# A change to a kernel

A Trainium2 kernel in raw Bass for eight cores. Each change is traced through the code before it is run; then its result is given, and at the end why.

## The inputs

From the reference program:

~~~python
kernel_name = 'mk_sandwich_d1_jaxref_1024_e43c6b'
def setup_inputs(seed: int = 0):
    np.random.seed(seed)
    _w = jnp.asarray
    def _L0_attn_setup():
        import jax, jax.numpy as jnp
        import numpy as np
        B, T, C, NH = (32, 512, 1024, 16)
        DH = C // NH
        def _rope_tables(seq_len, dim):
            inv = 1.0 / 10000.0 ** (np.arange(0, dim, 2, dtype=np.float32) / dim)
            freqs = np.arange(seq_len, dtype=np.float32)[:, None] * inv[None, :]
            return (jnp.asarray(np.cos(freqs)), jnp.asarray(np.sin(freqs)))
        def _apply_rope(x, cos, sin):
            b, t, h, d = x.shape
            d2 = d // 2
            xv = x.reshape(b, t, h, d2, 2)
            x0, x1 = (xv[..., 0], xv[..., 1])
            c = cos[None, :t, None, :]
            s = sin[None, :t, None, :]
            o0 = x0 * c - x1 * s
            o1 = x0 * s + x1 * c
            return jnp.stack([o0, o1], axis=-1).reshape(b, t, h, d)
        key = jax.random.key(seed)
        ks = jax.random.split(key, 5)
        scale = 0.02
        return {'x': jax.random.normal(ks[0], (B, T, C), dtype=jnp.float32), 'Wq': jax.random.normal(ks[1], (C, C), dtype=jnp.float32) * scale, 'Wk': jax.random.normal(ks[2], (C, C), dtype=jnp.float32) * scale, 'Wv': jax.random.normal(ks[3], (C, C), dtype=jnp.float32) * scale, 'Wo': jax.random.normal(ks[4], (C, C), dtype=jnp.float32) * scale}
    _L0_attn_in = _L0_attn_setup()
    def _L0_ffn_setup():
        import jax, jax.numpy as jnp
        import numpy as np
        B, N, D = (4, 2048, 1024)
        SPARSITY = 0.01
        key = jax.random.key(seed)
        k1, k2, k3 = jax.random.split(key, 3)
        x = jax.random.normal(k1, (B, N, D), dtype=jnp.float32)
        spatial = jax.random.normal(k2, (D, D), dtype=jnp.float32) * 0.02
        freq = jnp.fft.fft(spatial, axis=-1)
        k = int(D * SPARSITY)
        mag = jnp.abs(freq)
        kth = jax.lax.top_k(mag, k)[0][:, -1:]
        w_sparse = jnp.where(mag >= kth, freq, 0.0 + 0j)
        bias = jax.random.normal(k3, (D,), dtype=jnp.float32) * 0.01
        return {'x': x, 'w_freq_real': jnp.real(w_sparse).astype(jnp.float32), 'w_freq_imag': jnp.imag(w_sparse).astype(jnp.float32), 'bias': bias}
    _L0_ffn_in = _L0_ffn_setup()
    _d = {
        "L0_attn_x": _L0_attn_in["x"],
        "L0_attn_Wq": _L0_attn_in["Wq"],
        "L0_attn_Wk": _L0_attn_in["Wk"],
        "L0_attn_Wv": _L0_attn_in["Wv"],
        "L0_attn_Wo": _L0_attn_in["Wo"],
        "L0_ffn_w_freq_real": _L0_ffn_in["w_freq_real"],
        "L0_ffn_w_freq_imag": _L0_ffn_in["w_freq_imag"],
        "L0_ffn_bias": _L0_ffn_in["bias"],
    }
    _x0 = _d["L0_attn_x"]
    _d["L0_attn_x"] = jax.random.normal(jax.random.fold_in(jax.random.key(seed), 1), (8, 2048, 1024), dtype=_x0.dtype)
    del _x0
    return _d
~~~

## The kernel

This version passes the check below. Parts that the changes do not touch are left out, as marked.

~~~python
import numpy as np
import ml_dtypes
import concourse.bass as bass
import concourse.mybir as mybir
from concourse.bass_utils import run_bass_kernel_spmd
from contextlib import ExitStack
F32, BF16 = mybir.dt.float32, mybir.dt.bfloat16
AF, ALU = mybir.ActivationFunctionType, mybir.AluOpType
bfd = ml_dtypes.bfloat16
T, D, NH, DH = 2048, 1024, 16, 64
NT = T // 128
NC = D // 128
# ... lines 13 to 17 left out
NB = 4
NX = 3
HS = NT // 2
def host_constants():
# ... lines 22 to 32 left out
    cosTt = np.ascontiguousarray(cosT.reshape(NT, 128, 32).transpose(1, 0, 2).reshape(128, NT * 32))
    sgn = np.concatenate([-sinT, sinT], axis=1)
    sinTt = np.ascontiguousarray(sgn.reshape(NT, 128, 64).transpose(1, 0, 2).reshape(128, NT * 64))
# ... lines 36 to 40 left out
def mirrored(W):
    i = np.arange(513); m = (D - i) % D
    G = np.stack([W[i][:, i].T, W[m][:, i].T, W[m][:, m].T, W[i][:, m].T])
# ... lines 44 to 51 left out
def build():
    nc = bass.Bass("TRN2", target_bir_lowering=False)
    H = lambda n, shp, dt=F32, kind="ExternalInput": nc.dram_tensor(n, shp, dt, kind=kind).ap()
    x_h = H("x", [T, D])
    wq_h = H("wqpt", [D, D]); wk_h = H("wkpt", [D, D])
    wv_h = H("wvt", [D, D]); wo_h = H("wot", [D, D])
    ct_h = H("ct", [128, 2052], BF16); st_h = H("st", [128, 2048], BF16); crow_h = H("crow", [1, 513], BF16)
    wm_h = [H("wrm", [128, 8192]), H("wim", [128, 8192])]
    wd_h = [H("wrd", [128, 16]), H("wid", [128, 16])]
    wo1_h = [H("wro", [1, 2052]), H("wio", [1, 2052])]
    bias_h = H("biasrow", [1, D])
    cosT_h = H("cost", [128, NT * 32]); sinT_h = H("sint", [128, NT * 64])
# ... lines 64 to 68 left out
    sb = lambda n, shp, dt=BF16: E(nc.sbuf_tensor(n, shp, dt))
    U0 = sb("U0", [128, 16384])
    U1 = sb("U1", [128, 16384])
    U2 = sb("U2", [128, 24576])
    Msb = sb("Msb", [128, 8192])
    W0 = sb("W0", [128, 8192])
    W1 = sb("W1", [128, 8192])
    xs = sb("xs", [128, NB * 1024], F32)
    x1g = sb("x1g", [128, NX * 1024], F32)
    hr = sb("hr", [128, 2 * NB * 1024])
    rec = sb("rec", [128, QG], F32)
    bst = sb("bst", [128, NSL * 12], F32)
    mv = sb("mv", [128, NSL * 2], F32)
    vv = sb("vv", [128, NSL], F32)
    rstd = sb("rstd", [128, NSL], F32)
# ... lines 84 to 98 stand in the diff
    d_hT = [S(f"d_hT{i}") for i in range(NB)]
    d_rT = [S(f"d_rT{i}") for i in range(NB)]
# ... lines 101 to 113 stand in the diff
    g_var, g_rstd, g_nmr, g_h2, g_out = S("g_var"), S("g_rstd"), S("g_nmr"), S("g_h2"), S("g_out")
    g_c4 = S("g_c4")
    hs, rop = hr[:, 0:4096], hr[:, 4096:8192]
    early = x1g[:].bitcast(BF16)
# ... lines 118 to 142 stand in the diff
    PT = xs[:].bitcast(BF16)[:, 4096:8192]
    pss_of = lambda i: (ps0, ps1)[i % 2]
    pv_of = lambda h: (ps2[:, 0:512], ps2[:, 512:1024])[h % 2]
    OT = [W0[:, 0:4096], W0[:, 4096:8192]]
    LASTQ = NQG - 1
    N14 = NT - 2
    late = U1[:].bitcast(F32)
    x1l = lambda n: slot(x1g, n, NX) if n < NT - 1 else late[:, 0:1024]
    h2s_of = lambda n: slot(h2s, n, 2) if n < N14 else U1[:, 4096 + 1024 * (n - N14):5120 + 1024 * (n - N14)]
    h2T_of = lambda n: slot(h2T, n, 2) if n < N14 else U1[:, 6144 + 1024 * (n - N14):7168 + 1024 * (n - N14)]
    xr_of = lambda n: slot(xs, n, 2) if n < N14 else slot(xs, n, NB)
    y4_of = lambda tc: late[:, 4096 + 1024 * tc:5120 + 1024 * tc]
    ps_tail = lambda qg, tc: ps3 if qg < LASTQ else (ps0, ps1, ps2, ps3)[tc]
    def ln_of(which, n):
        qg, tc = n // TCQ, n % TCQ
        if qg < LASTQ:
            k = {2: (0, 2, 5, 8), 3: (1, 3, 6, 9), 4: (4, 7, 10, 11)}[which][tc]
        else:
            k = {2: (0, 1, 3, 5), 3: (2, 4, 6, 7), 4: (8, 9, 10, 11)}[which][tc]
        return NT + 12 * qg + k
    sl1 = lambda t, n: t[:, n % NSL:n % NSL + 1]
# ... lines 164 to 188 stand in the diff
            if g + NB < NT:
                xload1(g + NB)
        def to_rT(r, U, g):
            e.wait_ge(v_rope, r + 1)
            e.dma_start(out=U[:].rearrange("p (c t) -> p c t", t=T)[:, :, 128 * g:128 * g + 128],
                        in_=slot(rop, r, NB).rearrange("p (c j) -> p c j", j=128),
                        transpose=True).then_inc(d_rT[r % NB], 16)
        for g in range(NB):
            xload1(g)
        for g in range(NT):
# ... lines 199 to 212 stand in the diff
            if n >= 2:
                e.wait_ge(t_ff, n - 1)
            e.dma_start(out=h2T_of(n).rearrange("p (c t) -> p c t", t=128),
                        in_=h2s_of(n).rearrange("p (c j) -> p c j", j=128),
                        transpose=True).then_inc(d_h2T[n % 2], 16)
            if n + 2 < N14:
                xload2(n + 2)
        def store(n):
            e.wait_ge(g_out, n + 1)
            e.dma_start(out=out_t[n], in_=x1l(n)).then_inc(d_out[n % NX], 16)
        for qg in range(LASTQ):
# ... lines 224 to 235 left out
            e.wait_ge(a_h2, tc + 1)
            e.dma_start(out=h2T_of(n + tc).rearrange("p (c t) -> p c t", t=128),
                        in_=h2s_of(n + tc).rearrange("p (c j) -> p c j", j=128),
                        transpose=True).then_inc(d_h2L[tc], 16)
        for tc in range(TCQ):
            e.wait_ge(v_last, tc + 1)
            e.dma_start(out=out_t[n + tc], in_=x1l(n + tc)).then_inc(d_out[(n + tc) % NX], 16)
        for i in range(NX):
# ... lines 244 to 273 stand in the diff
                e.wait_ge(g_const, 1)
            m = mv[:, 2 * (n % NSL):2 * (n % NSL) + 2]
            e.tensor_scalar(sl1(vv, n), m[:, 1:2], EPS, None, ALU.add).then_inc(g_var, 1)
            e.wait_ge(g_var, n + 1)
# ... lines 278 to 293 stand in the diff
            if h == 0:
                for i in range(NB):
                    e.wait_ge(d_rT[i], 16 * (NB + qg + 1))
            if hc >= NB:
                e.wait_ge(t_sc, HS * (hc - NB + 1))
            e.tensor_copy(qz[r0:r0 + 64, QG * (hc % NB):QG * (hc % NB) + QG],
                          U0[r0:r0 + 64, T * (h // 2) + QG * qg:T * (h // 2) + QG * qg + QG]).then_inc(g_qz, 1)
            e.wait_ge(g_qz, hc + 1)
        def after_oproj(n):
            qg, tc = n // TCQ, n % TCQ
            ln_scale(ln_of(2, n))
# ... lines 305 to 310 stand in the diff
                            ALU.mult, ALU.add).then_inc(g_h2, 1)
            e.wait_ge(g_h2, n + 1)
        def after_ffn(n):
            qg, tc = n // TCQ, n % TCQ
            m = ln_of(4, n)
            ln_scale(m)
            e.wait_ge(g_nmr, m + 1)
            e.wait_ge(v_fin, n + 1)
            e.tensor_scalar(x1l(n), x1l(n), sl1(nmr, ln_of(2, n)), sl1(nmr, m),
                            ALU.add, ALU.add).then_inc(g_out, 1)
            e.wait_ge(g_out, n + 1)
# ... lines 322 to 339 stand in the diff
                    elif h == 3:
                        after_oproj(n + 1)
                    elif h == 5:
                        after_ffn(n)
                    elif h == 7:
                        after_oproj(n + 2)
                    elif h == 9:
                        after_ffn(n + 1)
                    elif h == 11:
                        after_oproj(n + 3)
                    elif h == 13:
                        after_ffn(n + 2)
                    elif h == 15:
                        after_ffn(n + 3)
        def last_shift(n):
            e.wait_ge(g_nmr, ln_of(4, n) + 1)
            e.tensor_tensor(sl1(csum, n), sl1(nmr, ln_of(2, n)), sl1(nmr, ln_of(4, n)), ALU.add).then_inc(g_c4, 1)
        n = TCQ * LASTQ
        for k in range(8):
            ln_scale(NT + 12 * LASTQ + k)
        for tc in range(TCQ):
            ln_scale(ln_of(4, n + tc))
# ... lines 362 to 381 stand in the diff
        def statA(i, b, m):
            if m == 1:
# ... lines 384 to 390 stand in the diff
        last_movA = lambda i: Crow if i in (0, 3) else None
        def statB(i, b, m):
            if m == 1:
                return lambda kc: Ct[:, 513 * kc + 512:513 * kc + 513]
            if i < 2:
                return lambda kc: Ct[:, 513 * kc + 128 * b:513 * kc + 128 * b + 128]
            return lambda kc: St[:, 512 * kc + 128 * b:512 * kc + 128 * b + 128]
        def last_statB(i, b, m):
            return Crow[:, 512:513] if m == 1 else Crow[:, 128 * b:128 * b + 128]
        movB = lambda i, kc: X_v[i][:, 512 * kc:512 * kc + 512]
        colB = lambda i, kc: X_c[i][:, kc:kc + 1]
# ... lines 402 to 444 stand in the diff
                e.wait_ge(a_vev, NT - 3 + g)
            else:
                e.wait_ge(v_rope, g - 3)
            proj(ps_of(g), g, W1).then_inc(t_kp, 1)
        e.wait_ge(d_wq, 16)
        for g in range(NT):
            e.wait_ge(v_rope, NT + g - 3)
            proj(ps_of(g), g, W0).then_inc(t_qp, 1)
        NI = NQG * NH * HS
        def scores(i):
            hc, j = i // HS, i % HS
            h = hc % NH
# ... lines 457 to 463 stand in the diff
                        e.wait_ge(d_rT[k], 16 * (NT // NB))
                e.wait_ge(v_rope, NT + 13 + i)
            else:
                e.wait_ge(a_exp, i - 1)
            ps = pss_of(i)
            for k in range(2):
                kt = 2 * j + k
                ins = e.matmul(ps[:, 512 * k:512 * k + 512],
                               U1[:, T * (h // 2) + 128 * kt:T * (h // 2) + 128 * kt + 128],
                               qz[:, QG * (hc % NB):QG * (hc % NB) + QG], start=True, stop=True)
            ins.then_inc(t_sc, 1)
        def values(i):
# ... lines 476 to 478 left out
            if j == 0:
                if hc >= 2:
                    e.wait_ge(v_ot, hc - 1)
                elif hc == 0:
                    e.wait_ge(a_vev, NT)
                    e.wait_ge(v_rope, NT + 15)
            e.wait_ge(a_exp, i + 1)
            for k in range(2):
                kt = 2 * j + k
                o = 1536 * kt + 192 * (h // 2) + 64 * (h % 2)
                ins = e.matmul(pv, U2[:, o:o + 128], PT[:, 1024 * (i % NB) + 512 * k:1024 * (i % NB) + 512 * k + 512],
                               start=(kt == 0), stop=(kt == NT - 1))
            ins.then_inc(t_pv, 1)
        def oproj_part(n, m):
            qg, tc = n // TCQ, n % TCQ
            ps, ng, kc = ps_tail(qg, tc), m // NC, m % NC
            if m == 0:
                if tc == 0:
                    e.wait_ge(v_ot, NH * (qg + 1))
                    if qg == 0:
                        e.wait_ge(d_wo, 16)
                        e.wait_ge(v_rope, 2 * NT)
                if qg == LASTQ:
                    if tc == 0:
                        e.wait_ge(a_exp, NI)
                    elif tc == 3:
                        e.wait_ge(v_fin, TCQ * LASTQ)
                elif tc == 0 and qg > 0:
                    e.wait_ge(v_fin, n)
                elif tc == 1:
                    e.wait_ge(v_x1, n)
                elif tc >= 2:
                    e.wait_ge(v_fin, n - 1)
            ins = e.matmul(ps[:, 512 * ng:512 * ng + 512],
                           OT[qg % 2][:, QG * kc + 128 * tc:QG * kc + 128 * tc + 128],
                           W1[:, 1024 * kc + 512 * ng:1024 * kc + 512 * ng + 512],
                           start=(kc == 0), stop=(kc == NC - 1))
            if m == 15:
                ins.then_inc(t_op, 1)
        def ffn_part(n, m):
            qg, tc = n // TCQ, n % TCQ
            ps, ng, kc = ps_tail(qg, tc), m // (NC + 1), m % (NC + 1)
            if m == 0:
                if qg < LASTQ:
                    e.wait_ge(d_h2T[n % 2], 16 * (n // 2 + 1))
                else:
                    e.wait_ge(d_h2L[tc], 16)
# ... lines 526 to 532 stand in the diff
                    e.wait_ge(v_x1, n + 2)
                else:
                    e.wait_ge(v_x1, n + 1)
            half = ps[:, 512 * ng:512 * ng + 512]
            if kc < NC:
                ins = e.matmul(half, h2T_of(n)[:, 128 * kc:128 * kc + 128],
                               Msb[:, 1024 * kc + 512 * ng:1024 * kc + 512 * ng + 512],
                               start=(kc == 0), stop=False)
            else:
                ins = e.matmul(half, onesb, biasb[0:1, 512 * ng:512 * ng + 512],
                               start=False, stop=True)
            if m == 17:
# ... lines 545 to 550 stand in the diff
            if phase % 8 in (0, 1, 3, 5):
                for m in range(16 * u // 12, 16 * (u + 1) // 12):
                    oproj_part(n, m)
            else:
                for m in range(18 * u // 12, 18 * (u + 1) // 12):
                    ffn_part(n, m)
        scores(0); scores(1)
# ... lines 558 to 563 left out
            behind(i)
        n = TCQ * LASTQ
        for tc in range(TCQ):
            for m in range(16):
                oproj_part(n + tc, m)
        for tc in range(TCQ):
            for m in range(18):
# ... lines 571 to 606 stand in the diff
                e.wait_ge(g_nmr, n - NSL + 1)
            e.bn_stats(b[:, 0:6], src[:, 0:512])
            e.bn_stats(b[:, 6:12], src[:, 512:1024]).then_inc(v_st, 1)
            e.wait_ge(v_st, n + 1)
            e.bn_aggr(mv[:, 2 * (n % NSL):2 * (n % NSL) + 2], b).then_inc(v_mv, 1)
        def ln_hoist(g):
            e.wait_ge(d_x[g % NB], 16 * (g // NB + 1))
            ln_stats(g, slot(xs, g, NB))
        def rope(r, ps_view, out_tile, g, done):
            ct = cosb[:, 32 * g:32 * g + 32].rearrange("p (a b) -> p a b", a=1).to_broadcast((128, 32, 32))
            st = sinb[:, 64 * g:64 * g + 64].rearrange("p (a two b) -> p a two b", a=1, two=2)
# ... lines 618 to 620 left out
            s4 = rsc.rearrange("p (h two j) -> p h two j", two=2, j=32)
# ... lines 622 to 624 left out
            e.tensor_tensor(out_tile, out_tile, rsc, ALU.add).then_inc(done, 1)
        def rope_of(r, ps, g):
            if r >= NB:
                e.wait_ge(d_rT[r % NB], 16 * (r // NB))
            if r >= 1:
                e.wait_ge(v_rope, r)
            rope(r, ps, slot(rop, r, NB), g, v_rope)
        for g in range(NT):
            ln_hoist(g)
        e.wait_ge(d_tab, 32)
        for g in range(NT):
            e.wait_ge(t_kp, g + 1)
            rope_of(g, ps_of(g), g)
# ... lines 638 to 643 stand in the diff
            o, l = 64 * (h % 2), 64 * (1 - h % 2)
# ... lines 645 to 650 stand in the diff
                            rec[o:o + 64, :], ALU.mult).then_inc(v_ot, 1)
        def after_oproj(n):
            qg, tc = n // TCQ, n % TCQ
            m = ln_of(2, n)
            e.wait_ge(t_op, n + 1)
            ln_stats(m, ps_tail(qg, tc))
# ... lines 657 to 662 stand in the diff
            e.wait_ge(v_x1, n + 1)
            ln_stats(ln_of(3, n), x1l(n))
        def after_ffn(n):
            qg, tc = n // TCQ, n % TCQ
            m = ln_of(4, n)
            e.wait_ge(t_ff, n + 1)
            ln_stats(m, ps_tail(qg, tc))
            e.wait_ge(g_rstd, m + 1)
            e.wait_ge(g_h2, n + 1)
            e.scalar_tensor_tensor(x1l(n), ps_tail(qg, tc), sl1(rstd, m), x1l(n),
                                   ALU.mult, ALU.add).then_inc(v_fin, 1)
        for qg in range(NQG):
# ... lines 675 to 680 stand in the diff
                    elif h == 3:
                        after_oproj(n + 1)
                    elif h == 5:
                        after_ffn(n)
                    elif h == 7:
                        after_oproj(n + 2)
                    elif h == 9:
                        after_ffn(n + 1)
                    elif h == 11:
                        after_oproj(n + 3)
                    elif h == 13:
                        after_ffn(n + 2)
                    elif h == 15:
# ... lines 694 to 698 left out
        def last_residual(tc):
            m = ln_of(2, n + tc)
            if tc < 2:
                e.wait_ge(d_xr[tc], 16 * (NT // 2 - 1))
# ... lines 703 to 707 left out
            e.scalar_tensor_tensor(x1l(n + tc), ps_tail(LASTQ, tc), sl1(rstd, m), xr_of(n + tc),
                                   ALU.mult, ALU.add).then_inc(v_x1, 1)
# ... lines 710 to 714 left out
        def last_sum(tc):
            e.wait_ge(a_y4, tc + 1)
            e.tensor_tensor(x1l(n + tc), x1l(n + tc), y4_of(tc), ALU.add).then_inc(v_last, 1)
# ... lines 718 to 721 left out
        last_stats2(3)
        last_residual(2); last_residual(3)
        last_stats4(0); last_stats4(1)
        last_sum(0)
        last_stats4(2)
        last_sum(1)
        last_stats4(3)
# ... lines 729 to 759 stand in the diff
                         scale=sl1(rstd, g)).then_inc(a_h, 1)
        for g in range(3):
            h_apply(g)
        for g in range(NT):
            if g + 3 < NT:
# ... lines 765 to 775 stand in the diff
            e.wait_ge(g_nmr, m + 1)
            if tc < 2:
                e.wait_ge(d_h2T[tc], 16 * (NT // 2 - 2))
            e.activation(h2s_of(n + tc), x1l(n + tc), AF.Identity, bias=sl1(nmr, m),
                         scale=sl1(rstd, m)).then_inc(a_h2, 1)
        for tc in range(TCQ):
            e.wait_ge(g_c4, tc + 1)
# ... lines 783 to 786 left out
def make_inmaps(ins):
# ... lines 788 to 790 left out
    wrm, wrd, wro = mirrored(ins["L0_ffn_w_freq_real"])
    wim, wid, wio = mirrored(ins["L0_ffn_w_freq_imag"])
    base = dict(
        wqpt=np.ascontiguousarray(ins["L0_attn_Wq"][f].T[phi]),
        wkpt=np.ascontiguousarray(ins["L0_attn_Wk"][f].T[phi]),
        wvt=np.ascontiguousarray(ins["L0_attn_Wv"].T[phi]),
        wot=np.ascontiguousarray(ins["L0_attn_Wo"].T[:, phi]),
        ct=ct, st=st, crow=crow, wrm=wrm, wim=wim, wrd=wrd, wid=wid, wro=wro, wio=wio,
        biasrow=np.ascontiguousarray(ins["L0_ffn_bias"][phi].reshape(1, D)),
        cost=cosTt, sint=sinTt, ones128=ones128)
    x = ins["L0_attn_x"]
    return [dict(base, x=np.ascontiguousarray(x[b][:, phi])) for b in range(x.shape[0])]
_CACHE = {}
def kernel(L0_attn_x, L0_attn_Wq, L0_attn_Wk, L0_attn_Wv, L0_attn_Wo,
           L0_ffn_w_freq_real, L0_ffn_w_freq_imag, L0_ffn_bias):
    ins = dict(L0_attn_x=np.asarray(L0_attn_x), L0_attn_Wq=np.asarray(L0_attn_Wq),
# ... lines 807 to 814 left out
    in_maps = make_inmaps(ins)
# ... lines 816 to 818 left out
~~~

## The check

Each version is built for the chip and then run in the instruction-level simulator with its race detector on. The run must end, and the outputs must be finite and agree with the reference within bounds. A version can fail by a data race, a semaphore race, a deadlock, NaN or inf, wrong values, a read of memory that it has not written, or a refusal by the build. The simulator fills memory that was never written with NaN and refuses most reads of bytes that still belong to an earlier tile.

## Change 1, to the kernel above

~~~diff
--- before.py
+++ after.py
@@ -84,15 +84,17 @@
     nmr = sb("nmr", [128, NSL], F32)
     mhalf = sb("mhalf", [128, 1], F32)
     csum = sb("csum", [128, NSL], F32)
+    ccol = sb("ccol", [128, 16], F32)
     psA = E(nc.psum_tensor("psA", [128, 2048], F32))
     psB = E(nc.psum_tensor("psB", [128, 2048], F32))
     ps0, ps1 = psA[:, 0:1024], psA[:, 1024:2048]
     ps2, ps3 = psB[:, 0:1024], psB[:, 1024:2048]
     S = lambda n: E(nc.semaphore(n))
     d_tab, d_ones = S("d_tab"), S("d_ones")
-    d_p0t, d_wedge = S("d_p0t"), S("d_wedge")
-    d_wm = [[S(f"d_wr{i}") for i in range(4)], [S(f"d_wi{i}") for i in range(4)]]
-    d_wk, d_wv, d_wq, d_wo, d_bias = S("d_wk"), S("d_wv"), S("d_wq"), S("d_wo"), S("d_bias")
+    d_p0t, d_wedge = S("d_p0t"), [S("d_wedge0"), S("d_wedge1")]
+    d_wm = [S("d_wm0"), S("d_wm1")]
+    d_wv = [S("d_wv0"), S("d_wv1")]
+    d_wk, d_wq, d_wo, d_bias = S("d_wk"), S("d_wq"), S("d_wo"), S("d_bias")
     d_x = [S(f"d_x{i}") for i in range(NB)]
     d_xr = [S("d_xr0"), S("d_xr1")]
     d_xl = [S("d_xl0"), S("d_xl1")]
@@ -101,13 +103,13 @@
     d_h2T = [S("d_h2T0"), S("d_h2T1")]
     d_h2L = [S(f"d_h2L{i}") for i in range(TCQ)]
     d_out = [S(f"d_out{i}") for i in range(NX)]
-    t_xa, t_mb, t_vp, t_kp, t_qp = S("t_xa"), S("t_mb"), S("t_vp"), S("t_kp"), S("t_qp")
+    t_m, t_vp, t_kp, t_qp = S("t_m"), S("t_vp"), S("t_kp"), S("t_qp")
     t_sc, t_pv, t_op, t_ff = S("t_sc"), S("t_pv"), S("t_op"), S("t_ff")
     v_half, v_fold, v_pq = S("v_half"), S("v_fold"), S("v_pq")
     v_st, v_mv = S("v_st"), S("v_mv")
     v_rs, v_rope = S("v_rs"), S("v_rope")
     v_rc, v_ot, v_x1, v_fin, v_last = S("v_rc"), S("v_ot"), S("v_x1"), S("v_fin"), S("v_last")
-    a_xa, a_ab = S("a_xa"), S("a_ab")
+    a_m = S("a_m")
     a_h, a_vev, a_exp = S("a_h"), S("a_vev"), S("a_exp")
     a_h2, a_y4 = S("a_h2"), S("a_y4")
     g_m, g_const, g_qz = S("g_m"), S("g_const"), S("g_qz")
@@ -118,25 +120,28 @@
     rsc, cosb, sinb = early[:, 0:1024], early[:, 1024:1536], early[:, 1536:2560]
     qz, biasb, onesb = hr[:, 0:2048], hr[0:1, 2048:3072], hr[0:1, 3072:3200]
     h2s, h2T = hr[:, 4096:6144], hr[:, 6144:8192]
-    Wm = [U1[:].bitcast(F32), U2[:, 0:16384].bitcast(F32)]
-    tabC, tabS = U2[:, 16384:20480], U2[:, 20480:24576]
+    Wm = [xs[:, 0:2048], x1g[:, 0:2048]]
+    tabC, tabS = hr[:, 4096:8192], W0[:, 4096:8192]
     Ct, Crow = tabC[:, 0:2052], tabC[0:1, 2056:2569]
     St = tabS[:, 0:2048]
-    F_v = [U0[:, 2048 * i:2048 * i + 2048] for i in range(4)]
-    X_v = [U0[:, 8192 + 2048 * i:8192 + 2048 * i + 2048] for i in range(4)]
+    F_v = [Msb[:, 2048 * i:2048 * i + 2048] for i in range(4)]
+    X_v = [W1[:, 2048 * i:2048 * i + 2048] for i in range(4)]
     Fd_v = [tabC[:, 3200:3204], tabC[:, 3204:3208]]
-    Fo_ee, Fo_oe = tabS[0:1, 2048:2561], tabS[0:1, 2564:3076]
+    Fo = [tabS[0:1, 2048:2561], tabS[0:1, 2564:3076]]
     X_c = {0: tabC[:, 3208:3212], 3: tabC[:, 3212:3216]}
     X1e, X2e = tabS[0:1, 3080:3593], tabC[0:1, 2576:3088]
-    Wd = [rsc[:, 0:32].bitcast(F32), rsc[:, 32:64].bitcast(F32)]
-    scr = hr[:].bitcast(F32)
-    Wo1 = [Msb[0:1, 0:4104].bitcast(F32), scr[0:1, 2044:4096]]
-    ab_s = [scr[:, 0:513], scr[:, 520:1032]]
-    p_s, r_s = scr[:, 1040:1553], scr[:, 1560:2073]
-    q_s, t_s = scr[:, 2080:2592], scr[:, 2600:3112]
-    ae_s, be_s = scr[0:1, 3120:3633], scr[0:1, 520:1032]
-    PSX = [psA[:, 0:513], psA[:, 1024:1536], psA[:, 1536:2048], psB[:, 0:513]]
-    PSe = [psB[0:1, 1024:1537], psA[0:1, 1024:1536]]
+    Wd = [x1g[:, 2100:2116], x1g[:, 2116:2132]]
+    Wo1 = x1g[0:1, 0:2052]
+    quarter = lambda nb, k: ((x1g, xs)[nb % 2])[:, 512 * k:512 * k + 512] if k < 4 else \
+        x1g[:, 2048 + 512 * (nb % 2):2560 + 512 * (nb % 2)]
+    edge_q = [quarter(0, 0)[0:1], quarter(0, 1)[0:1]]
+    psG = [psB[:, 1024:1536], psB[:, 1536:2048]]
+    SIZES = [5, 4, 4, 5] * 4 + [3, 5, 4] + [5, 4, 5, 4] * 4 + [3, 5, 5]
+    FIRST = [sum(SIZES[:k]) for k in range(len(SIZES) + 1)]
+    NPA, NPIECE = 19, len(SIZES)
+    M_START = 12
+    def units_by(i):
+        return max(0, min(FIRST[-1], 5 * (i - M_START + 1) // 3))
     slot = lambda t, i, n: t[:, 1024 * (i % n):1024 * (i % n) + 1024]
     ps_of = lambda g: (ps0, ps1, ps2, ps3)[g % 4]
     Vp = U2[:].rearrange("p (g c w j) -> p g c w j", c=NC, w=3, j=64)
@@ -164,25 +169,12 @@
     blk = E(nc.Block())
     @blk.sync
     def _(e):
-        for w in range(2):
-            e.dma_start(out=Wd[w], in_=wd_h[w][:]).then_inc(d_wedge, 16)
-            e.dma_start(out=Wo1[w], in_=wo1_h[w][:]).then_inc(d_wedge, 16)
-        for db in range(4):
-            for w in range(2):
-                e.dma_start(out=Wm[w][:, 2048 * db:2048 * db + 2048],
-                            in_=wm_h[w][:, 2048 * db:2048 * db + 2048]).then_inc(d_wm[w][db], 16)
-            if db == 0:
-                e.dma_start(out=Ct, in_=ct_h[:]).then_inc(d_p0t, 16)
-                e.dma_start(out=St, in_=st_h[:]).then_inc(d_p0t, 16)
-                e.dma_start(out=Crow, in_=crow_h[:]).then_inc(d_p0t, 16)
         def xload1(g):
             if g >= NB:
                 e.wait_ge(a_h, g - NB + 1)
             e.dma_start(out=slot(xs, g, NB), in_=x_t[g]).then_inc(d_x[g % NB], 16)
         def to_hT(g):
             e.wait_ge(a_h, g + 1)
-            if g == 0:
-                e.wait_ge(t_mb, 5)
             e.dma_start(out=U0[:].rearrange("p (c t) -> p c t", t=T)[:, :, 128 * g:128 * g + 128],
                         in_=slot(hs, g, NB).rearrange("p (c j) -> p c j", j=128),
                         transpose=True).then_inc(d_hT[g % NB], 16)
@@ -199,14 +191,32 @@
             to_hT(g)
         for g in range(NT):
             to_rT(g, U1, g)
+            if g == 0:
+                e.wait_ge(a_h, NT)
+                e.dma_start(out=Wm[0], in_=wm_h[0][:, 0:2048]).then_inc(d_wm[0], 16)
         def xload2(n):
-            if n == 0:
-                e.wait_ge(a_h, NT)
             if n >= 2:
                 e.wait_ge(v_x1, n - 1)
             e.dma_start(out=slot(xs, n, 2), in_=x_t[n]).then_inc(d_xr[n % 2], 16)
         for g in range(NT):
             to_rT(NT + g, U0, g)
+        for i in range(NB):
+            e.wait_ge(d_rT[i], 16 * (2 * NT // NB))
+        e.dma_start(out=Wd[0], in_=wd_h[0][:]).then_inc(d_wedge[0], 16)
+        e.dma_start(out=Wd[1], in_=wd_h[1][:]).then_inc(d_wedge[0], 16)
+        e.dma_start(out=Wo1, in_=wo1_h[0][:]).then_inc(d_wedge[0], 16)
+        e.dma_start(out=Ct, in_=ct_h[:]).then_inc(d_p0t, 16)
+        e.dma_start(out=St, in_=st_h[:]).then_inc(d_p0t, 16)
+        e.dma_start(out=Crow, in_=crow_h[:]).then_inc(d_p0t, 16)
+        e.wait_ge(v_fold, 3)
+        e.dma_start(out=Wo1, in_=wo1_h[1][:]).then_inc(d_wedge[1], 16)
+        for b in range(1, 8):
+            if b == 1:
+                e.wait_ge(v_fold, 4 + 2)
+            else:
+                e.wait_ge(v_fold, 4 + 2 * (b - 1))
+            e.dma_start(out=Wm[b % 2], in_=wm_h[b % 2][:, 2048 * (b // 2):2048 * (b // 2) + 2048]).then_inc(d_wm[b % 2], 16)
+        e.wait_ge(g_m, 16)
         xload2(0); xload2(1)
         def to_h2T(n):
             e.wait_ge(g_h2, n + 1)
@@ -244,30 +254,13 @@
             e.wait_ge(d_out[i], 16 * ((NT - 1 - i) // NX + 1))
     @blk.gpsimd
     def _(e):
-        e.dma_start(out=cosb[:], in_=cosT_h[:]).then_inc(d_tab, 16)
-        e.dma_start(out=sinb[:], in_=sinT_h[:]).then_inc(d_tab, 16)
         def wload(dst, src, sem):
             e.dma_start(out=dst.rearrange("p (r c) -> p r c", c=1024),
                         in_=src.rearrange("(r p) c -> p r c", p=128)).then_inc(sem, 16)
         e.memset(mhalf[:], -0.5).then_inc(g_const, 1)
-        e.wait_ge(d_wm[1][3], 16)
-        wload(W0[:], wv_h, d_wv)
-        e.wait_ge(d_wv, 16)
-        wload(W1[:], wk_h, d_wk)
-        for nb in range(4):
-            up, dn = 1024 * nb, 1024 * (4 + nb)
-            e.wait_ge(v_pq, 4 * nb + 4)
-            e.tensor_tensor(Msb[:, up:up + 512], p_s[:, 0:512], q_s, ALU.add).then_inc(g_m, 1)
-            e.tensor_tensor(Msb[:, up + 513:up + 1024], p_s[:, 1:512], q_s[:, 1:512], ALU.subtract).then_inc(g_m, 1)
-            e.tensor_copy(Msb[:, up + 512:up + 513], p_s[:, 512:513]).then_inc(g_m, 1)
-            e.tensor_tensor(Msb[:, dn:dn + 512], r_s[:, 0:512], t_s, ALU.subtract).then_inc(g_m, 1)
-            e.tensor_tensor(Msb[:, dn + 513:dn + 1024], r_s[:, 1:512], t_s[:, 1:512], ALU.add).then_inc(g_m, 1)
-            e.tensor_copy(Msb[:, dn + 512:dn + 513], r_s[:, 512:513]).then_inc(g_m, 1)
-        e.wait_ge(a_ab, 10)
-        e.wait_ge(g_m, 24)
-        e.tensor_tensor(Msb[0:1, 4096:4608], ae_s[:, 0:512], be_s, ALU.subtract).then_inc(g_m, 1)
-        e.tensor_tensor(Msb[0:1, 4609:5120], ae_s[:, 1:512], be_s[:, 1:512], ALU.add).then_inc(g_m, 1)
-        e.tensor_copy(Msb[0:1, 4608:4609], ae_s[:, 512:513]).then_inc(g_m, 1)
+        for k in range(2):
+            e.dma_start(out=W0[:].rearrange("p (r c) -> p r c", c=1024)[:, :, 512 * k:512 * k + 512],
+                        in_=wv_h.rearrange("(r p) c -> p r c", p=128)[:, :, 512 * k:512 * k + 512]).then_inc(d_wv[k], 16)
         def ln_scale(n):
             e.wait_ge(v_mv, n + 1)
             if n == 0:
@@ -278,16 +271,15 @@
             e.tensor_tensor(sl1(rstd, n), sl1(vv, n), mhalf[:], ALU.pow).then_inc(g_rstd, 1)
             e.wait_ge(g_rstd, n + 1)
             e.tensor_scalar(sl1(nmr, n), m[:, 0:1], sl1(rstd, n), -1.0, ALU.mult, ALU.mult).then_inc(g_nmr, 1)
-        for g in range(4):
+        for g in range(NT):
             ln_scale(g)
-        e.wait_ge(t_mb, 5)
-        e.memset(Vp[:, :, :, 1, :], 1.0).then_inc(g_const, 1)
-        for g in range(4, NT):
-            ln_scale(g)
+            e.memset(Vp[:, g, :, 1, :], 1.0).then_inc(g_const, 1)
+            if g == 3:
+                wload(W1[:], wk_h, d_wk)
+                e.dma_start(out=cosb[:], in_=cosT_h[:]).then_inc(d_tab, 16)
+                e.dma_start(out=sinb[:], in_=sinT_h[:]).then_inc(d_tab, 16)
         e.wait_ge(t_vp, NT)
         wload(W0[:], wq_h, d_wq)
-        e.wait_ge(t_kp, NT)
-        wload(W1[:], wo_h, d_wo)
         def q_half(hc):
             qg, h = hc // NH, hc % NH
             r0 = 64 * (h % 2)
@@ -305,6 +297,8 @@
             m = ln_of(3, n)
             ln_scale(m)
             e.wait_ge(g_nmr, m + 1)
+            if n == 0:
+                e.wait_ge(t_m, NPIECE)
             if n >= 2:
                 e.wait_ge(d_h2T[n % 2], 16 * (n // 2))
             e.tensor_scalar(h2s_of(n), x1l(n), sl1(rstd, m), sl1(nmr, m),
@@ -322,18 +316,47 @@
         for i in range(NB):
             e.wait_ge(d_hT[i], 16 * (NT // NB))
         e.wait_ge(g_nmr, NT)
+        e.wait_ge(g_const, NT + 1)
         for i in range(NB):
             zero = 64 * (1 - i % 2)
             e.memset(qz[zero:zero + 64, QG * i:QG * i + QG], 0.0).then_inc(g_const, 1)
-            e.wait_ge(g_const, i + 3)
+            e.wait_ge(g_const, NT + i + 2)
         e.dma_start(out=onesb, in_=ones_h[:]).then_inc(d_ones, 16)
         e.dma_start(out=biasb, in_=bias_h[:]).then_inc(d_bias, 16)
+        def m_rows(nb):
+            r, q, t, p = quarter(nb, 0), quarter(nb, 1), quarter(nb, 3), quarter(nb, 4)
+            up, dn = 1024 * nb, 1024 * (4 + nb)
+            e.wait_ge(v_pq, 4 * nb + 4)
+            e.tensor_tensor(Msb[:, up:up + 512], p, q, ALU.add).then_inc(g_m, 1)
+            e.tensor_tensor(Msb[:, up + 513:up + 1024], p[:, 1:512], q[:, 1:512], ALU.subtract).then_inc(g_m, 1)
+            e.tensor_tensor(Msb[:, dn:dn + 512], r, t, ALU.subtract).then_inc(g_m, 1)
+            e.tensor_tensor(Msb[:, dn + 513:dn + 1024], r[:, 1:512], t[:, 1:512], ALU.add).then_inc(g_m, 1)
+            e.wait_ge(g_m, 4 * nb + 4)
+        def m_edges():
+            mcol = Msb[:].rearrange("p (r c) -> p r c", c=1024)
+            pa, pd = [ccol[:, 4 * k:4 * k + 4].rearrange("p (r c) -> p r c", c=1) for k in range(2)]
+            e.wait_ge(a_m, NPIECE)
+            e.tensor_tensor(mcol[:, 0:4, 512:513], pa, pd, ALU.add).then_inc(g_m, 1)
+            e.tensor_tensor(mcol[:, 4:8, 512:513], pa, pd, ALU.subtract).then_inc(g_m, 1)
+            e.wait_ge(g_m, 18)
+            ae, be = edge_q
+            e.tensor_tensor(Msb[0:1, 4096:4608], ae, be, ALU.subtract).then_inc(g_m, 1)
+            e.tensor_tensor(Msb[0:1, 4609:5120], ae[:, 1:512], be[:, 1:512], ALU.add).then_inc(g_m, 1)
+            e.tensor_copy(Msb[0:1, 4608:4609], ccol[0:1, 8:9]).then_inc(g_m, 1)
+            e.wait_ge(g_m, 21)
+            e.wait_ge(t_m, NPIECE)
+            wload(W1[:], wo_h, d_wo)
         q_half(0); q_half(1); q_half(2)
         for qg in range(NQG):
             n = TCQ * (qg - 1)
             for h in range(NH):
                 if NH * qg + h + 3 < NH * NQG:
                     q_half(NH * qg + h + 3)
+                if qg == 0:
+                    if h in (8, 10, 11, 12):
+                        m_rows((8, 10, 11, 12).index(h))
+                    elif h == 13:
+                        m_edges()
                 if qg > 0:
                     if h == 1:
                         after_oproj(n)
@@ -362,20 +385,21 @@
             last_shift(n + tc)
     @blk.tensor
     def _(e):
-        def product(i, b, m, stat, mov, last_stat, last_mov, col):
-            ps = PSX[i] if m == 128 else PSe[i]
-            rows = stat(i, b, m)
+        def product_part(ps, i, b, m, stage, j):
+            stat, mov, last_stat, last_mov, col = stage
             last = last_mov(i)
-            for kc in range(4):
-                ins = e.matmul(ps[:, 0:512], rows(kc), mov(i, kc), start=(kc == 0), stop=(kc == 3 and last is None))
+            rows = 128 if m == 128 else 1
+            if j < 4:
+                return e.matmul(ps[0:rows, 0:512], stat(i, b, m)(j), mov(i, j), start=(j == 0),
+                                stop=(j == 3 and last is None))
+            return e.matmul(ps[0:rows, 0:512], last_stat(i, b, m), last[:, 0:512], start=False, stop=True)
+        def product_column(out, i, b, m, stage):
+            stat, mov, last_stat, last_mov, col = stage
+            last = last_mov(i)
+            for j in range(4):
+                ins = e.matmul(out, stat(i, b, m)(j), col(i, j), start=(j == 0), stop=(j == 3 and last is None))
             if last is not None:
-                ins = e.matmul(ps[:, 0:512], last_stat(i, b, m), last[:, 0:512], start=False, stop=True)
-            if i in (0, 3):
-                for kc in range(4):
-                    ins = e.matmul(ps[:, 512:513], rows(kc), col(i, kc), start=(kc == 0),
-                                   stop=(kc == 3 and last is None))
-                if last is not None:
-                    ins = e.matmul(ps[:, 512:513], last_stat(i, b, m), last[:, 512:513], start=False, stop=True)
+                ins = e.matmul(out, last_stat(i, b, m), last[:, 512:513], start=False, stop=True)
             return ins
         ctc = lambda kc: Ct[:, 513 * kc:513 * kc + 512]
         stc = lambda kc: St[:, 512 * kc:512 * kc + 512]
@@ -384,7 +408,7 @@
                 return lambda kc: Fd_v[i][:, kc:kc + 1]
             return lambda kc: F_v[i][:, 512 * kc + 128 * b:512 * kc + 128 * b + 128]
         def last_statA(i, b, m):
-            f = Fo_ee if i == 0 else Fo_oe
+            f = Fo[0] if i == 0 else Fo[1]
             return f[:, 512:513] if m == 1 else f[:, 128 * b:128 * b + 128]
         movA = lambda i, kc: ctc(kc) if i in (0, 3) else stc(kc)
         colA = lambda i, kc: Ct[:, 513 * kc + 512:513 * kc + 513]
@@ -402,43 +426,63 @@
         last_movB = lambda i: (X1e, X2e)[i] if i < 2 else None
         A = (statA, movA, last_statA, last_movA, colA)
         B = (statB, movB, last_statB, last_movB, colB)
-        e.wait_ge(d_p0t, 48)
-        for db in range(4):
-            e.wait_ge(v_fold, 4 + 4 * (db + 1))
-            for i in range(4):
-                if db > 0:
-                    e.wait_ge(a_xa, 4 * (db - 1) + i + 1)
-                product(i, db, 128, *A).then_inc(t_xa, 1)
-        e.wait_ge(a_xa, 14)
-        product(0, 4, 1, *A).then_inc(t_xa, 1)
-        product(1, 4, 1, *A).then_inc(t_xa, 1)
-        e.wait_ge(a_xa, 18)
-        for nb in range(4):
-            if nb > 0:
-                e.wait_ge(a_ab, 2 * nb)
-                e.wait_ge(v_pq, 4 * nb)
-            for i in range(4):
-                ins = product(i, nb, 128, *B)
-            ins.then_inc(t_mb, 1)
-        e.wait_ge(a_ab, 8)
-        e.wait_ge(v_pq, 16)
-        product(0, 4, 1, *B)
-        product(1, 4, 1, *B).then_inc(t_mb, 1)
-        def proj(ps, g, W):
+        def m_part(u):
+            k = sum(1 for f in FIRST[1:] if f <= u)
+            j, ps = u - FIRST[k], psG[k % 2]
+            if j == 0:
+                if k >= 2:
+                    e.wait_ge(a_m, k - 1)
+                if k == 0:
+                    e.wait_ge(d_p0t, 48)
+                    e.wait_ge(v_rope, 2 * NT)
+                if k < 16 and k % 4 == 0:
+                    e.wait_ge(v_fold, 4 + 4 * (k // 4 + 1))
+                if k == NPA:
+                    e.wait_ge(a_m, NPA)
+            if k < 16:
+                ins = product_part(ps, k % 4, k // 4, 128, A, j)
+            elif k == 16:
+                if j > 0:
+                    return
+                for db in range(4):
+                    product_column(ps[:, db:db + 1], 0, db, 128, A)
+                    product_column(ps[:, 4 + db:5 + db], 3, db, 128, A)
+                product_column(ps[0:1, 8:9], 0, 4, 1, A).then_inc(t_m, 1)
+                return
+            elif k < NPA:
+                ins = product_part(ps, k - 17, 4, 1, A, j)
+            elif k < NPA + 16:
+                ins = product_part(ps, (0, 3, 1, 2)[(k - NPA) % 4], (k - NPA) // 4, 128, B, j)
+            elif k == NPA + 16:
+                if j > 0:
+                    return
+                for nb in range(4):
+                    product_column(ps[:, nb:nb + 1], 0, nb, 128, B)
+                    product_column(ps[:, 4 + nb:5 + nb], 3, nb, 128, B)
+                product_column(ps[0:1, 8:9], 0, 4, 1, B).then_inc(t_m, 1)
+                return
+            else:
+                ins = product_part(ps, k - NPA - 17, 4, 1, B, j)
+            if j == SIZES[k] - 1:
+                ins.then_inc(t_m, 1)
+        def proj(ps, g, W, landed=None):
             for ng in range(2):
+                if landed is not None:
+                    e.wait_ge(landed[ng], 16)
                 for kc in range(NC):
                     ins = e.matmul(ps[:, 512 * ng:512 * ng + 512],
                                    U0[:, T * kc + 128 * g:T * kc + 128 * g + 128],
                                    W[:, 1024 * kc + 512 * ng:1024 * kc + 512 * ng + 512],
                                    start=(kc == 0), stop=(kc == NC - 1))
             return ins
-        e.wait_ge(a_ab, 10)
-        e.wait_ge(d_wv, 16)
         for g in range(NT):
             e.wait_ge(d_hT[g % NB], 16 * (g // NB + 1))
             if g >= 4:
                 e.wait_ge(a_vev, g - 3)
-            proj(ps_of(g), g, W0).then_inc(t_vp, 1)
+            if g == 0:
+                proj(ps_of(g), g, W0, d_wv).then_inc(t_vp, 1)
+            else:
+                proj(ps_of(g), g, W0).then_inc(t_vp, 1)
         e.wait_ge(d_wk, 16)
         for g in range(NT):
             if g < 4:
@@ -457,7 +501,7 @@
             if j == 0:
                 e.wait_ge(g_qz, hc + 1)
                 if hc == 0:
-                    e.wait_ge(g_const, NB + 2)
+                    e.wait_ge(g_const, NT + NB + 1)
             if i < 2:
                 if i == 0:
                     for k in range(NB):
@@ -526,7 +570,7 @@
                 if n == 0:
                     e.wait_ge(d_bias, 16)
                     e.wait_ge(d_ones, 16)
-                    e.wait_ge(g_m, 27)
+                    e.wait_ge(g_m, 21)
                 if tc == 3 and qg < LASTQ:
                     e.wait_ge(v_fin, n)
                 elif qg < LASTQ:
@@ -545,6 +589,9 @@
                 ins.then_inc(t_ff, 1)
         def behind(s):
             phase, u = (s - 136) // 16, (s - 136) % 16
+            if s < 128:
+                for m in range(units_by(s - 1), units_by(s)):
+                    m_part(m)
             if s < 136 or u >= 12:
                 return
             n = TCQ * (phase // 8) + (0, 1, 0, 2, 1, 3, 2, 3)[phase % 8]
@@ -571,36 +618,6 @@
                 ffn_part(n + tc, m)
     @blk.vector
     def _(e):
-        e.wait_ge(d_wedge, 64)
-        for w in range(2):
-            op = (ALU.add, ALU.subtract)[w]
-            e.tensor_tensor(Wd[w][:, 0:8], Wd[w][:, 0:8], Wd[w][:, 8:16], op).then_inc(v_half, 1)
-            e.tensor_tensor(Wo1[w][:, 0:1026], Wo1[w][:, 0:1026], Wo1[w][:, 1026:2052], op).then_inc(v_half, 1)
-        e.wait_ge(v_half, 4)
-        e.tensor_tensor(Fd_v[0], Wd[0][:, 0:4], Wd[0][:, 4:8], ALU.add).then_inc(v_fold, 1)
-        e.tensor_tensor(Fd_v[1], Wd[1][:, 0:4], Wd[1][:, 4:8], ALU.add).then_inc(v_fold, 1)
-        e.tensor_tensor(Fo_ee, Wo1[0][:, 0:513], Wo1[0][:, 513:1026], ALU.add).then_inc(v_fold, 1)
-        e.tensor_tensor(Fo_oe, Wo1[1][:, 0:512], Wo1[1][:, 513:1025], ALU.subtract).then_inc(v_fold, 1)
-        for db in range(4):
-            for w in range(2):
-                blk_w = Wm[w][:, 2048 * db:2048 * db + 2048]
-                e.wait_ge(d_wm[w][db], 16)
-                e.tensor_tensor(blk_w[:, 0:1024], blk_w[:, 0:1024], blk_w[:, 1024:2048],
-                                (ALU.add, ALU.subtract)[w]).then_inc(v_half, 1)
-                e.wait_ge(v_half, 4 + 2 * db + w + 1)
-                for i, op in (((0, ALU.add), (2, ALU.subtract)), ((1, ALU.add), (3, ALU.subtract)))[w]:
-                    e.tensor_tensor(F_v[i].rearrange("p (k d) -> p k d", d=512)[:, :, 128 * db:128 * db + 128],
-                                    blk_w[:, 0:512].rearrange("p (k d) -> p k d", d=128),
-                                    blk_w[:, 512:1024].rearrange("p (k d) -> p k d", d=128), op).then_inc(v_fold, 1)
-        for nb in range(4):
-            e.wait_ge(t_mb, nb + 1)
-            e.wait_ge(a_ab, 2 * nb + 2)
-            if nb > 0:
-                e.wait_ge(g_m, 6 * nb)
-            e.tensor_tensor(p_s, ab_s[0], PSX[3], ALU.add).then_inc(v_pq, 1)
-            e.tensor_tensor(r_s, ab_s[0], PSX[3], ALU.subtract).then_inc(v_pq, 1)
-            e.tensor_tensor(q_s, PSX[2], ab_s[1], ALU.subtract).then_inc(v_pq, 1)
-            e.tensor_tensor(t_s, PSX[2], ab_s[1], ALU.add).then_inc(v_pq, 1)
         def ln_stats(n, src):
             b = bst[:, 12 * (n % NSL):12 * (n % NSL) + 12]
             if n >= NSL:
@@ -638,6 +655,46 @@
         for g in range(NT):
             e.wait_ge(t_qp, g + 1)
             rope_of(NT + g, ps_of(g), g)
+        def edge_fold(w):
+            op = (ALU.add, ALU.subtract)[w]
+            e.wait_ge(d_wedge[w], (48, 16)[w])
+            if w == 0:
+                e.tensor_tensor(Wd[0][:, 0:8], Wd[0][:, 0:8], Wd[0][:, 8:16], ALU.add)
+                e.tensor_tensor(Wd[1][:, 0:8], Wd[1][:, 0:8], Wd[1][:, 8:16], ALU.subtract)
+            e.tensor_tensor(Wo1[:, 0:1026], Wo1[:, 0:1026], Wo1[:, 1026:2052], op).then_inc(v_half, 1)
+            e.wait_ge(v_half, 1 + (0, 2)[w])
+            if w == 0:
+                e.tensor_tensor(Fd_v[0], Wd[0][:, 0:4], Wd[0][:, 4:8], ALU.add).then_inc(v_fold, 1)
+                e.tensor_tensor(Fd_v[1], Wd[1][:, 0:4], Wd[1][:, 4:8], ALU.add).then_inc(v_fold, 1)
+                e.tensor_tensor(Fo[0], Wo1[:, 0:513], Wo1[:, 513:1026], ALU.add).then_inc(v_fold, 1)
+            else:
+                e.tensor_tensor(Fo[1][:, 0:512], Wo1[:, 0:512], Wo1[:, 513:1025], ALU.subtract).then_inc(v_fold, 1)
+        def fold(b):
+            db, w, blk_w = b // 2, b % 2, Wm[b % 2]
+            e.wait_ge(d_wm[w], 16 * (db + 1))
+            if b == 0:
+                e.wait_ge(t_qp, NT)
+            e.tensor_tensor(blk_w[:, 0:1024], blk_w[:, 0:1024], blk_w[:, 1024:2048],
+                            (ALU.add, ALU.subtract)[w]).then_inc(v_half, 1)
+            e.wait_ge(v_half, (2, 4)[b > 0] + max(b - 1, 0))
+            for i, op in (((0, ALU.add), (2, ALU.subtract)), ((1, ALU.add), (3, ALU.subtract)))[w]:
+                e.tensor_tensor(F_v[i].rearrange("p (k d) -> p k d", d=512)[:, :, 128 * db:128 * db + 128],
+                                blk_w[:, 0:512].rearrange("p (k d) -> p k d", d=128),
+                                blk_w[:, 512:1024].rearrange("p (k d) -> p k d", d=128), op).then_inc(v_fold, 1)
+        def m_quarters(nb):
+            a, d, b, c, p = [quarter(nb, k) for k in range(5)]
+            e.wait_ge(a_m, NPA + 4 * nb + 4)
+            if nb >= 2:
+                e.wait_ge(g_m, 4 * nb - 4)
+            e.tensor_tensor(p, a, d, ALU.add)
+            e.tensor_tensor(a, a, d, ALU.subtract).then_inc(v_pq, 2)
+            e.wait_ge(v_pq, 4 * nb + 2)
+            e.tensor_tensor(d, c, b, ALU.subtract)
+            e.tensor_tensor(c, c, b, ALU.add).then_inc(v_pq, 2)
+        edge_fold(0)
+        fold(0)
+        edge_fold(1)
+        fold(1)
         def normalize(hc):
             qg, h = hc // NH, hc % NH
             pv = pv_of(hc)
@@ -645,6 +702,8 @@
             e.wait_ge(t_pv, HS * (hc + 1))
             if qg >= 2 and h == 0:
                 e.wait_ge(t_op, TCQ * (qg - 1))
+            elif qg == 1 and h == 0:
+                e.wait_ge(t_m, NPIECE)
             e.reciprocal(rec[o:o + 64, :], pv[l:l + 64, :]).then_inc(v_rc, 1)
             e.wait_ge(v_rc, hc + 1)
             e.tensor_tensor(OT[qg % 2][o:o + 64, QG * (h // 2):QG * (h // 2) + QG], pv[o:o + 64, :],
@@ -657,6 +716,8 @@
             e.wait_ge(d_xr[n % 2], 16 * (n // 2 + 1))
             if n >= NX:
                 e.wait_ge(d_out[n % NX], 16 * (n // NX))
+            else:
+                e.wait_ge(g_m, 21)
             e.wait_ge(g_rstd, m + 1)
             e.scalar_tensor_tensor(x1l(n), ps_tail(qg, tc), sl1(rstd, m), xr_of(n),
                                    ALU.mult, ALU.add).then_inc(v_x1, 1)
@@ -675,6 +736,11 @@
             n = TCQ * (qg - 1)
             for h in range(NH):
                 normalize(NH * qg + h)
+                if qg == 0:
+                    if h < 3:
+                        fold(2 * h + 2); fold(2 * h + 3)
+                    elif h in (8, 10, 11, 12):
+                        m_quarters((8, 10, 11, 12).index(h))
                 if qg > 0:
                     if h == 1:
                         after_oproj(n)
@@ -729,31 +795,8 @@
         last_sum(2); last_sum(3)
     @blk.scalar
     def _(e):
-        for db in range(4):
-            for i in range(4):
-                e.wait_ge(t_xa, 4 * db + i + 1)
-                if i in (0, 3):
-                    e.copy(X_c[i][:, db:db + 1], PSX[i][:, 512:513])
-                e.copy(X_v[i][:, 512 * db:512 * db + 512], PSX[i][:, 0:512]).then_inc(a_xa, 1)
-        e.wait_ge(t_xa, 17)
-        e.copy(X1e, PSe[0]).then_inc(a_xa, 1)
-        e.wait_ge(t_xa, 18)
-        e.copy(X2e, PSe[1]).then_inc(a_xa, 1)
-        for nb in range(4):
-            e.wait_ge(t_mb, nb + 1)
-            if nb > 0:
-                e.wait_ge(v_pq, 4 * nb)
-            e.copy(ab_s[0], PSX[0]).then_inc(a_ab, 1)
-            e.copy(ab_s[1], PSX[1]).then_inc(a_ab, 1)
-        e.wait_ge(t_mb, 5)
-        e.wait_ge(v_pq, 16)
-        e.copy(ae_s, PSe[0]).then_inc(a_ab, 1)
-        e.copy(be_s, PSe[1]).then_inc(a_ab, 1)
         def h_apply(g):
             e.wait_ge(g_nmr, g + 1)
-            if g == 0:
-                e.wait_ge(g_m, 27)
-                e.wait_ge(v_pq, 16)
             if g >= NB:
                 e.wait_ge(d_hT[g % NB], 16 * (g // NB))
             e.activation(slot(hs, g, NB), slot(xs, g, NB), AF.Identity, bias=sl1(nmr, g),
@@ -765,11 +808,37 @@
                 h_apply(g + 3)
             e.wait_ge(t_vp, g + 1)
             e.copy(Vp[:, g, :, 0:3:2, :], ps_of(g).rearrange("p (c w j) -> p c w j", w=2, j=64)).then_inc(a_vev, 1)
+        def m_out(k):
+            ps = psG[k % 2]
+            e.wait_ge(t_m, k + 1)
+            if k < 16:
+                e.copy(X_v[k % 4][:, 512 * (k // 4):512 * (k // 4) + 512], ps).then_inc(a_m, 1)
+            elif k == 16:
+                e.copy(tabC[:, 3208:3216], ps[:, 0:8])
+                e.copy(X1e[:, 512:513], ps[0:1, 8:9]).then_inc(a_m, 1)
+            elif k < NPA:
+                e.copy((X1e[:, 0:512], X2e)[k - 17], ps[0:1, :]).then_inc(a_m, 1)
+            elif k < NPA + 16:
+                nb, j = (k - NPA) // 4, (k - NPA) % 4
+                if nb == 0 and j == 0:
+                    e.wait_ge(v_fold, 20)
+                if nb >= 2 and j == 0:
+                    e.wait_ge(g_m, 4 * (nb - 1))
+                e.copy(quarter(nb, j), ps).then_inc(a_m, 1)
+            elif k == NPA + 16:
+                e.copy(ccol[:, 0:8], ps[:, 0:8])
+                e.copy(ccol[0:1, 8:9], ps[0:1, 8:9]).then_inc(a_m, 1)
+            else:
+                e.wait_ge(g_m, 12)
+                e.copy(edge_q[k - NPA - 17], ps[0:1, :]).then_inc(a_m, 1)
         for i in range(NQG * NH * HS):
             e.wait_ge(t_sc, i + 1)
             if i >= NB:
                 e.wait_ge(t_pv, i - NB + 1)
             e.activation(slot(PT, i, NB), pss_of(i), AF.Exp, scale=0.125).then_inc(a_exp, 1)
+            for k in range(NPIECE):
+                if units_by(i - 3) < FIRST[k + 1] <= units_by(i - 2):
+                    m_out(k)
         n = TCQ * LASTQ
         for tc in range(TCQ):
             m = ln_of(3, n + tc)
~~~

### Trace

1. Hunks, in order.
- Allocation: `ccol` [128,16] F32 is new. `d_wedge`, `d_wm`, `d_wv` are regrouped. `t_xa,t_mb,a_xa,a_ab` become `t_m,a_m`.
- Views: `Wm` is xs/x1g columns 0:2048, `tabC` is hr 4096:8192, `tabS` is W0's upper half, `F_v` is Msb, `X_v` is W1. `quarter`, `psG` (the two banks of ps3), `SIZES` and `units_by` are new.
- Sync: weight and table loads move behind the rope transposes.
- GpSimd: wv comes first, in two halves; ones are set per g; `m_rows` and `m_edges` sit in qg 0; wo loads after them.
- TensorE: `m_part` runs inside `behind`.
- VectorE: `edge_fold`, `fold`, `m_quarters`. ScalarE: `m_out`.

2. Piece arithmetic. `SIZES` has 16+3+16+3 = 38 entries. Stage A sums to 72, then 3+5+4 gives 84, stage B 72 gives 156, then 13 gives 169. Stage A rows i=0,3 have `last_movA` Crow, so 5,4,4,5 fits. Stage B's order (0,3,1,2) needs 5,4,5,4, which fits. Edge pieces 17,18 are 5,4 and 36,37 are 5,5, also right. Pieces 16 and 35 emit at j=0 only, with their own `t_m`. `units_by(113)` is 170, capped to 169, so all issue before `s < 128`.

3. Fold counters. `v_half`: edge_fold(0) gives 1, fold(0) 2, edge_fold(1) 3, fold(1) 4, fold(7) 10; the waits 1, 2, 3, 4 and `4 + b - 1` match. `v_fold`: 3, 5, 6, 8, then 6+2b, ending at 20. Does Wm[1] overwrite Wo1, which shares x1g row 0? Its load waits 6, the count after `Fo[1]` is formed from Wo1. The second Wo1 load waits 3, after `Fo[0]`. Reload b waits 2b+2, exactly the end of fold(b-2). Each `d_wm` has one load in flight, and `d_wedge[0]` is awaited only at its full 48, so partial DMA counts, of which the Trainium skill's DMA page warns, pass no wait.

4. First use of the moved memory.
- Wm[0] in xs waits `a_h, NT`, so both the statistics and the activations have read the slots. PT begins at fp32 column 2048, which is disjoint.
- x1g holds rsc/cosb/sinb, and hr 4096: holds rop. Sync waits all `d_rT` at 128, which follows every rope.
- tabS overlays wq; the same wait implies every q projection finished.
- W1 as `X_v` is first written after `t_m`, later on the TensorE queue than the k projections. Msb has no earlier user.

5. Last use of the moved memory.
- OT[1] covers tabS: `elif qg == 1 and h == 0: e.wait_ge(t_m, NPIECE)` holds the first write.
- h2s/h2T cover tabC: GpSimd waits `t_m, NPIECE` at n == 0, and the h2T transpose follows `g_h2`.
- W1 receives wo after `e.wait_ge(t_m, NPIECE)`.
- x1l slots wait `g_m, 21`; xload2 waits `g_m, 16`, after the last xs quarter is read.
- F_v is overwritten by `m_rows(0)` only after `v_pq` 4, hence `a_m` 23, hence all stage A matmuls.

6. PSUM. psG occupies ps3. Piece 0 waits `v_rope, 2 * NT`, so the last q view is read. Piece k waits `a_m, k - 1`, the evacuation of piece k-2, same bank. Could oproj of n=0 overwrite the final pieces? It waits `d_wo`, whose load follows `e.wait_ge(a_m, NPIECE)`. Column groups in pieces 16 and 35 each finish before the next starts; the PSUM page says a starting matmul clears bits, not data, so finished columns survive.

7. Values. Quarters are a, d, b, c, p for i=0, 3, 1, 2. p=a+d, then a becomes r=a-d, d becomes q=c-b, c becomes t=c+b; these are the removed formulas. `m_rows` reads r, q, t, p from 0, 1, 3, 4. Column 512 becomes pa±pd from ccol, and element 4608 is rewritten after `g_m` 18. g_m totals 16+2+3 = 21, which the FFN waits for. All columns of all eight rows are covered.

8. Quarter reuse. nb=0 and 2 share x1g; `m_out` waits `g_m` 4, after m_rows(0). nb=3 waits 8. nb=0 waits `v_fold` 20, past every fold. Edge rows wait `g_m` 12, after nb=2 left x1g. Reused p slots wait `4 * nb - 4`.

9. VectorE pairs with no wait between. `p=a+d` then `a=a-d` is a write after a read, not a read after a write; the Vector page describes a pipeline flush between operations and flags only stale reads. Wd is read after `v_half`, carried by a later instruction of the same strict FIFO. `then_inc(v_pq, 2)` yields 4nb+2 and 4nb+4, as awaited. Whether a compute increment of 2 is accepted is a small doubt, since the overview names 1.

10. Deadlock around `if k == NPA: e.wait_ge(a_m, NPA)`. At s=62 the units are 83 and 84, so piece 18 ends and piece 19 waits at once. ScalarE evacuates piece 18 in its iteration 64, since `units_by(62)` = 85. That iteration needs `t_sc` 65, from scores(64), and `t_pv` 61. With scores(0) and scores(1) issued up front, scores(64) belongs to loop trip 62, and `behind(i)` is that trip's last line. The loop's own lines are left out; the two-trip lag is consistent with them.

11. The other engines' blocking. m_quarters(0) comes after normalize(8), needing `t_pv` 72 and `a_m` 23. Piece 22 ends at s=73 and is evacuated at 75; TensorE can run to i=87 on `v_ot` 9. nb=1: units 120 at s=83, free until 103 from normalize(10). nb=2: 138 at s=94, evacuated 96, bound 111 at hc=14. nb=3: 156 at s=105, evacuated 107, bound 119. GpSimd in m_rows(2) has already supplied q_half(14), enough until scores(120). m_edges needs `a_m` 38 near i=115 and q_half(16) is done. No cycle appears.

12. ones and wv. `g_const` reaches 1+16, then 17+NB; waits NT+1, NT+i+2 and NT+NB+1 agree. The wv halves have separate semaphores, both awaited at g=0. The removed `h_apply` and `to_hT` waits guarded hr scratch and U0's `F_v` and `X_v`, which no longer live there.

13. Space. ccol adds 64 bytes per partition; NSL lies in a left-out line, so the total cannot be formed.

14. Weighing. No fault emerged. The riskiest new access is `m_part`'s reuse of ps3 and W1 ahead of oproj, closed by `e.wait_ge(t_m, NPIECE)` before the wo load together with the `a_m` wait. Remaining doubts are the unseen loop order, the increment of 2 and the unsynchronised in-place VectorE writes. The forecast is a pass.

Verdict before the run: it passes the check (chance of passing: 77 in 100).

### Result

The version passed the check. It also gave the right result on a Trainium2 chip.

## Why change 1 passed

A near version failed with a data race:

~~~text
RaceCondition: Serialization hazard (Pool instruction with Q7 core 4 writing SBUF partitions 64-79 then Pool instruction with Q7 core 0 writing SBUF partitions 64-79): the earlier instruction is Pool instruction #74 and engine Pool is only synchronized with Pool instructions through #73 when the current instruction issues; two Q7 cores both reading, or both writing, the same 16 SBUF partitions at the same time can corrupt data and hang the Pool engine (seen on trn2 hardware). Make the Pool engine wait for the earlier instruction's completion before it issues the current one.
Earlier instruction:
[cut]
~~~

From that version to this one:

~~~diff
--- before.py
+++ after.py
@@ -217,5 +217,5 @@
                 e.wait_ge(v_fold, 4 + 2 * (b - 1))
             e.dma_start(out=Wm[b % 2], in_=wm_h[b % 2][:, 2048 * (b // 2):2048 * (b // 2) + 2048]).then_inc(d_wm[b % 2], 16)
-        e.wait_ge(g_m, 6)
+        e.wait_ge(g_m, 16)
         xload2(0); xload2(1)
         def to_h2T(n):
@@ -317,4 +317,5 @@
             e.wait_ge(d_hT[i], 16 * (NT // NB))
         e.wait_ge(g_nmr, NT)
+        e.wait_ge(g_const, NT + 1)
         for i in range(NB):
             zero = 64 * (1 - i % 2)
~~~

The easiest break was on Pool's own queue. In the new loop `e.memset(Vp[:, g, :, 1, :], 1.0)` follows `ln_scale(g)`, so the g=15 memset comes after the last increment of `g_nmr`, and `e.wait_ge(g_nmr, NT)` does not cover it. The next compute instruction is the `qz` memset with i=0, where `zero = 64 * (1 - i % 2)` is 64.

The rule comes from the message: two Q7 cores must not write the same 16 partitions at once. Cores count from the operand's start partition, so core 4 of the 128-partition `Vp` memset and core 0 of the `qz` memset both write partitions 64-79. That the bytes differ does not help. The GPSIMD page adds that consecutive Pool instructions are no barrier between cores.

`e.wait_ge(g_const, NT + 1)` closes it: the `mhalf` memset gives 1 and the sixteen `Vp` memsets give 16, so 17 means all finished. Without that line the near version stopped with Pool synchronized only through #73 while #74 was outstanding, likely the g=15 `Vp` memset.

In the earlier kernel the one `Vp` memset stood before `ln_scale` for g=4 to 15, and the wait on `g_nmr` covered those later Pool instructions.

The trace in hindsight. The forecast was right. No step decided this risk: step 12 recounted "`g_const` reaches 1+16", which is correct, but only as a count, and step 9 looked at unwaited neighbours on VectorE, not on Pool.

Step 3 is false in one case: "Reload b waits 2b+2, exactly the end of fold(b-2)". For b=2 the wait is 6, while fold(0) ends at 5; the wait is later and still safe. Step 1's "weight and table loads move behind the rope transposes" is not true of the first `Wm[0]` load: it is issued after `to_rT(0, U1, 0)` alone, and its wait on `a_h`, which step 4 names, makes it safe.

Step 10 rested on left-out loop lines, step 13 on an unseen NSL. The passing run, with the right result on the chip, settles the loop order, the increment of 2 and the in-place VectorE writes for this program.

To carry over. When a Pool write is moved behind the last awaited Pool instruction, check whether a Pool instruction that follows with no wait between writes from another start partition: if different Q7 cores then write the same 16 partitions, a wait that covers the write, or an explicit drain, is needed.
